# A change to a kernel

A Trainium2 kernel in raw Bass. Each change is traced through the code before it is run; then its result is given, and at the end why.

## The inputs

From the reference program:

~~~python
kernel_name = 'mk_dlrm_tower_d1_rec_r8_42eb0e'
~~~

The reference program's inputs, by name, type and shape:

~~~text
dense_ctx: float32 [512, 16]
ids: int32 [512, 39]
tbl_0: float32 [125000, 16]
tbl_1: float32 [12500, 16]
tbl_2: float32 [1250, 16]
tbl_3: float32 [1000, 16]
tbl_4: float32 [1250, 16]
tbl_5: float32 [1000, 16]
tbl_6: float32 [125000, 16]
tbl_7: float32 [1250, 16]
tbl_8: float32 [1250, 16]
tbl_9: float32 [125000, 16]
tbl_10: float32 [125000, 16]
tbl_11: float32 [12500, 16]
tbl_12: float32 [1250, 16]
tbl_13: float32 [125000, 16]
tbl_14: float32 [1000, 16]
tbl_15: float32 [125000, 16]
tbl_16: float32 [1250, 16]
tbl_17: float32 [1000, 16]
tbl_18: float32 [1250, 16]
tbl_19: float32 [1250, 16]
tbl_20: float32 [1000, 16]
tbl_21: float32 [1250, 16]
tbl_22: float32 [1000, 16]
tbl_23: float32 [125000, 16]
tbl_24: float32 [125000, 16]
tbl_25: float32 [1250, 16]
tbl_26: float32 [1250, 16]
tbl_27: float32 [125000, 16]
tbl_28: float32 [1000, 16]
tbl_29: float32 [125000, 16]
tbl_30: float32 [1250, 16]
tbl_31: float32 [1000, 16]
tbl_32: float32 [1250, 16]
tbl_33: float32 [1000, 16]
tbl_34: float32 [1250, 16]
tbl_35: float32 [125000, 16]
tbl_36: float32 [125000, 16]
tbl_37: float32 [1250, 16]
tbl_38: float32 [1250, 16]
W_top1: float32 [272, 512]
b_top1: float32 [512]
W_top2: float32 [512, 256]
b_top2: float32 [256]
W_top3: float32 [256, 1]
L0_rec_W0: float32 [1, 1521, 128]
L0_rec_W1: float32 [1, 4992, 128]
~~~

## The kernel

This version passes the check below. Parts that the changes do not touch are left out, as marked.

~~~python
from contextlib import ExitStack
import concourse.bass as bass
from concourse import mybir
F32 = mybir.dt.float32
BF16 = mybir.dt.bfloat16
F16 = mybir.dt.float16
F32R = mybir.dt.float32r
I32 = mybir.dt.int32
U8 = mybir.dt.uint8
ACT = mybir.ActivationFunctionType
ALU = mybir.AluOpType
B, M, D = 512, 39, 16
H = 128
CH = 128
NCH = B // CH
BB = 32
NB = CH // BB
GB = 8
NG = BB // GB
COLS = BB * D
P3 = 3 * M
PAIRS = M * (M + 1) // 2
NT = -(-PAIRS // 128)
FULL = NT - 1
LEFT = PAIRS - 128 * FULL
ROWS = [128] * FULL + [96]
# ... lines 27 to 39 stand in the diff
VOCAB = [125000, 12500, 1250, 1000, 1250, 1000, 125000, 1250, 1250, 125000, 125000, 12500, 1250, 125000, 1000, 125000,
         1250, 1000, 1250, 1250, 1000, 1250, 1000, 125000, 125000, 1250, 1250, 125000, 1000, 125000, 1250, 1000, 1250,
         1000, 1250, 125000, 125000, 1250, 1250]
# ... lines 43 to 48 stand in the diff
        def sb(name, shape, dt=F32):
            return ctx.enter_context(nc.sbuf_tensor(name, shape, dt))
        def bank(name):
            return ctx.enter_context(nc.psum_tensor(name, [128, 512], F32))
        def sem(name):
            return ctx.enter_context(nc.semaphore(name))
        ids_sb = sb("ids_sb", [128, NCH * M], I32)
        pair_w = sb("pair_w", [128, NT, H])
# ... lines 57 to 62 stand in the diff
        wt2 = sb("wt2", [128, M1, F2])
        bt2 = sb("bt2", [128, M2])
        wt3 = sb("wt3", [128, M2])
        dense_sb = sb("dense_sb", [DENSE, B])
        idb = sb("idb", [128, 128], BF16)
# ... lines 68 to 74 stand in the diff
        with ExitStack() as early:
            def sb_early(name, shape, dt=F32):
                return early.enter_context(nc.sbuf_tensor(name, shape, dt))
            wa = sb_early("wa", [128, NT, H])
# ... lines 79 to 81 left out
            ids_h = sb_early("ids_h", [NS, B], F16)
            eye_f = sb_early("eye_f", [NS, NS])
            eye_h = sb_early("eye_h", [NS, NS], F16)
# ... lines 85 to 101 stand in the diff
        y_sb = sb("y_sb", [1, B])
        w1_sb = sb("w1_sb", [128, M, H])
        pair_bank = [bank("pair_bank0"), bank("pair_bank1")]
        turn_bank = bank("turn_bank")
        x1_bank = bank("x1_bank")
        x1_turn_bank = bank("x1_turn_bank")
        g_bank = [bank("g_bank0"), bank("g_bank1")]
        misc_bank = bank("misc_bank")
        h1_banks = ([turn_bank] * M1, [pair_bank[0], pair_bank[1], x1_bank, misc_bank])
        h2_banks = ([turn_bank] * M2, [turn_bank, g_bank[0]])
# ... lines 112 to 117 stand in the diff
        eye_in = sem("eye_in")
# ... lines 119 to 121 left out
        tab_in = [sem(f"tab_in{n}") for n in range(len(SETS))]
        small_ids_ok = sem("small_ids_ok")
        tab_hi = sem("tab_hi")
        tab_low = sem("tab_low")
        onehot_done = sem("onehot_done")
        looked_up = sem("looked_up")
        looked_ok = sem("looked_ok")
        low_ok = sem("low_ok")
# ... lines 130 to 135 stand in the diff
        split_left = sem("split_left")
        split_mid = sem("split_mid")
        split_done = sem("split_done")
        turned = sem("turned")
        x3_a = sem("x3_a")
        x3_b = sem("x3_b")
        pair_sel = sem("pair_sel")
        sq_done = sem("sq_done")
        hi_act = sem("hi_act")
        hi_dve = sem("hi_dve")
        lo_done = sem("lo_done")
        pair_w_sum = sem("pair_w_sum")
        touched = sem("touched")
        pair_w_done = sem("pair_w_done")
        pair_w_split = sem("pair_w_split")
        xs_ones = sem("xs_ones")
        xt_done = sem("xt_done")
        xs_hi_done = sem("xs_hi_done")
# ... lines 154 to 160 stand in the diff
        x1_done = sem("x1_done")
        g_mm = sem("g_mm")
# ... lines 163 to 173 left out
        def wait(eng, s, value):
            if value > 0:
# ... lines 176 to 181 stand in the diff
        def pieces(c):
# ... lines 183 to 192 stand in the diff
        block = ctx.enter_context(nc.Block())
        @block.sync
        def _(sp):
            def spread(k):
                sp.wait_ge(xs_lo_done, k + 1)
# ... lines 198 to 203 left out
            sp.dma_start(ids_i[:, :], small_ids).then_inc(ids_t_in, 16)
            sp.dma_start(eye_f[:, :], ident_f[0:NS, 0:NS]).then_inc(eye_in, 16)
            sp.dma_start(row_id[:, :, :], row_ids).then_inc(row_id_in, 16)
            for n, (f0, w, rows) in enumerate(SETS):
# ... lines 208 to 233 stand in the diff
        @block.gpsimd
# ... lines 235 to 241 stand in the diff
                        in_offset=bass.IndirectOffsetOnAxis(ap=ids_sb[:, c * M + f:c * M + f + 1], axis=0),
                    ).then_inc(gathered[c], 16)
        @block.tensor
        def _(pe):
            def turn(c, half, to):
                pe.wait_ge(split_first_done, pieces(c))
                pe.wait_ge(split_mid, pieces(c))
# ... lines 249 to 260 stand in the diff
                pe.matmul(pair_bank[n % 2][0:ROWS[t], :], sel[:, t, 0:ROWS[t]], block_rows(k),
                          start=True, stop=True).then_inc(pair_sel, 1)
            def turn_x(k):
                wait(pe, xs_lo_done, k)
                pe.wait_ge(x3_b, k // NB + 1)
                for g in range(NG):
# ... lines 267 to 286 stand in the diff
            def contract_d(k, g):
                if g == 0:
                    pe.wait_ge(x1_rounded, k + 1)
                    pe.wait_ge(xblk_done[k % 2], SPREAD * (k // 2 + 1))
                wait(pe, g_dve if g % 2 else g_act, 2 * k + g // 2)
# ... lines 292 to 302 stand in the diff
                    pe.wait_ge(g_dve, 2 * NB * (c + 1))
                    wait(pe, y_kept, c)
                for i in range(i0, i1):
                    mm = pe.matmul(turn_bank[:, 0:CH], w1_sb[:, i, :], g_sb[:, c % 2, i, :], start=(i == 0), stop=(i == M - 1))
                if i1 == M:
                    mm.then_inc(z2_mm, 1)
# ... lines 309 to 315 left out
            def mlp1(c):
                pe.wait_ge(z2_done, c + 1)
                for m in range(M1):
                    for part in range(3):
                        mm = h1_part(c, m, part)
                    mm.then_inc(h1_mm, 1)
# ... lines 322 to 337 left out
            def mlp3(c, last=False):
                if not last:
                    pe.wait_ge(h2_done, M2 * (c + 1))
                for q in range(M2):
                    if last:
                        pe.wait_ge(h2_done, M2 * c + q + 1)
# ... lines 344 to 379 stand in the diff
                               eye_h[:, f:f + 1].to_broadcast([NS, SP]), ids_h[:, 0:CH], start=True, stop=True)
# ... lines 381 to 393 stand in the diff
                for r in range(rows):
                    pe.wait_ge(onehot_done, sum(at[2] for at in SETS[:n]) + r + 1)
                    for f in range(w):
                        mm = pe.matmul(look_bank[n][:, f * 3 * D:(f + 1) * 3 * D], onehot[n][:, r, f, :],
# ... lines 398 to 426 stand in the diff
            mlp3(NCH - 2)
            pe.wait_ge(xs_lo_done, K)
# ... lines 429 to 434 left out
            mlp2(NCH - 1, True)
            mlp3(NCH - 1, True)
        @block.vector
# ... lines 438 to 445 stand in the diff
                x = emb[:, c * M * D + f0 * D:c * M * D + f1 * D]
                dve.tensor_tensor(rest[:, fields], x, upper(x), ALU.subtract).then_inc(split_left, 1)
            def split_lo(c, f0=0, f1=M):
# ... lines 449 to 455 stand in the diff
                dve.wait_ge(small_ids_ok, n + 1)
                for r in range(rows):
# ... lines 458 to 497 stand in the diff
                dve.tensor_tensor(xs[:, k % 2, 1, :, 0:M], x_turned, xs[:, k % 2, 0, :, 0:M],
                                  ALU.subtract).then_inc(xs_lo_done, 1)
# ... lines 500 to 506 stand in the diff
                dve.tensor_copy(g_cols(k, g), g_bank[g % 2][:, 0:GC].rearrange("p (b i) -> p i b", b=GB)).then_inc(g_dve, 1)
            def relu1(c, last=False):
                for m in range(M1):
# ... lines 510 to 538 stand in the diff
                           0.0).then_inc(xblk_zero, 1)
# ... lines 540 to 542 left out
            dve.tensor_scalar(xs[:, :, 0, :, M], xs[:, :, 0, :, M].bitcast(F32), 1.0, None, ALU.add).then_inc(xs_ones, 1)
# ... lines 544 to 577 stand in the diff
            keep_g(K - 1, 3)
            relu1(NCH - 1, True)
        @block.scalar
        def _(act):
            def keep_turned(c):
                act.wait_ge(turned, 2 * c + 2)
                act.activation(x3[:, c % 2, :, D // 2:D, :].rearrange("p g d b -> p d g b"),
# ... lines 585 to 626 stand in the diff
                x_turned = misc_bank[:, 0:NG * MO].rearrange("p (g i) -> p g i", g=NG)[:, :, 0:M]
                act.activation(xs[:, k % 2, 0, :, 0:M], x_turned, ACT.Copy).then_inc(xs_hi_done, 1)
            def keep_g(k, g):
                act.wait_ge(g_mm, NG * k + g + 1)
                act.activation(g_cols(k, g), g_bank[g % 2][:, 0:GC].rearrange("p (b i) -> p i b", b=GB),
                               ACT.Copy).then_inc(g_act, 1)
            def keep_z2(c):
                act.wait_ge(z2_mm, c + 1)
                act.activation(z2[:, :], turn_bank[:, 0:CH], ACT.Copy).then_inc(z2_done, 1)
            def relu2(c, last=False):
                for m in range(M2):
                    act.wait_ge(h2_mm, M2 * c + (m + 1 if last else M2))
                    act.activation(h2[:, m, :], h2_banks[last][m][:, m * CH:(m + 1) * CH], ACT.Relu,
                                   bias=bt2[:, m:m + 1]).then_inc(h2_done, 1)
# ... lines 641 to 674 stand in the diff
                    act.wait_ge(id_spread, bank + 1)
                    cols = slice(bank * 4 * CH, min((bank + 1) * 4, NS) * CH)
                    last = act.activation(small_ids_h[:, cols], id_bank[bank][0:SP, 0:cols.stop - cols.start], ACT.Copy)
                last.then_inc(small_ids_ok, 1)
            def keep_table(n):
                act.wait_ge(tab_in[n], 32)
                f, r = SETS[n][1:]
                act.activation(tab_parts[n][:, :, :, 0, :].rearrange("p f r d -> p (f r) d"),
                               upper(tab[n][:, :, :, :].rearrange("p f r d -> p (f r d)")).rearrange("p (n d) -> p n d", d=D),
# ... lines 684 to 694 stand in the diff
            act.activation(ids_h[:, :], ids_i[:, :], ACT.Copy).then_inc(ids_t_ok, 1)
# ... lines 696 to 700 left out
# ... lines 701 to 727 stand in the diff
            keep_g(K - 1, 2)
            keep_z2(NCH - 1)
# ... lines 730 to 751 left out
    for n, (_, _, rows) in enumerate(SETS):
# ... lines 753 to 756 left out
    at = np.array(ORDER)
# ... lines 758 to 774 left out
    w1 = give("w1", x["L0_rec_W1"][0].reshape(M, H, H)[ORDER].reshape(M * H, H))
    w_top1 = give("w_top1", x["W_top1"][:2 * H])
    w_dense = give("w_dense", x["W_top1"][2 * H:])
    b_top1 = give("b_top1", x["b_top1"].reshape(M1, 128).T)
    w_top2 = give("w_top2", x["W_top2"])
    b_top2 = give("b_top2", x["b_top2"].reshape(M2, 128).T)
    w_top3 = give("w_top3", x["W_top3"].reshape(M2, 128).T)
    dense_t = give("dense_t", x["dense_ctx"].T)
    ident_f = give("ident_f", np.eye(128, dtype=np.float32))
    ident_b = give("ident_b", np.eye(128, dtype=ml_dtypes.bfloat16))
# ... lines 785 to 789 left out
~~~

## The check

Each version is built for the chip and then run in the instruction-level simulator with its race detector on. The run must end, and the outputs must be finite and agree with the reference within bounds. A version can fail by a data race, a semaphore race, a deadlock, NaN or inf, wrong values, a read of memory that it has not written, or a refusal by the build. The simulator fills memory that was never written with NaN and refuses most reads of bytes that still belong to an earlier tile.

## Change 1, to the kernel above

~~~diff
--- before.py
+++ after.py
@@ -27,13 +27,16 @@
 DVE_ROUNDS = (1, 3, 5)
 ACT_TO = [n - sum(m < n for m in DVE_ROUNDS) for n in range(NT + 1)]
 DVE_TO = [n - ACT_TO[n] for n in range(NT + 1)]
-DVE_X1_AT = 2
 LAG = 2
+LAG1 = 4
 MO = M + 1
 GC = MO * GB
 SPREAD = 16 * GB
 K = NCH * NB
+TILES = NT * K
 RING = 4
+RING2 = 8
+HOT = 5
 DENSE, F1, F2 = 16, 512, 256
 M1, M2 = F1 // 128, F2 // 128
 SP = 125
@@ -43,6 +46,7 @@
 ORDER = [f for v in (1250, 1000) for f in range(M) if VOCAB[f] == v] + [f for f in range(M) if VOCAB[f] > 1250]
 SETS = [(0, 8, 10), (8, 8, 10), (16, 9, 8)]
 NS = 25
+LOOKED = (3, 1, 1, 0)
 def build_tower(nc, ids, tables, pair_w_a, pair_w_b, touches, select, w1, w_top1, w_dense, b_top1, w_top2, b_top2, w_top3,
                 dense_t, ident_b, ident_f, small_ids, row_ids, small_tables, y):
     with ExitStack() as ctx:
@@ -57,6 +61,12 @@
         pair_w_hi = sb("pair_w_hi", [128, NT, H], F32R)
         pair_w_lo = sb("pair_w_lo", [128, FULL, H], F32R)
         sel = sb("sel", [P3, NT, 128], BF16)
+        later_ids = sb("later_ids", [SP, NCH - 2, 8, CH], F16)
+        row_id = sb("row_id", [SP, len(SETS), 10])
+        tab_parts0 = sb("tab_parts0", [SP, 8, 10, 3, D], BF16)
+        later_hot = sb("later_hot", [SP, HOT, 8, CH], BF16)
+        later_looked = sb("later_looked", [128, 8, 3, D])
+        later_low = sb("later_low", [128, 8 * D], I32)
         wt1 = sb("wt1", [128, 2, F1])
         wtd = sb("wtd", [DENSE, F1])
         bt1 = sb("bt1", [128, M1])
@@ -68,7 +78,7 @@
         idf = sb("idf", [128, 128])
         emb = sb("emb", [128, NCH * M * D])
         rest = sb("rest", [128, M * D])
-        parts = sb("parts", [128, 3, M, D], BF16)
+        parts = sb("parts", [128, D, 3, M], BF16)
         x3 = sb("x3", [P3, 2, NB * NG, D, GB], BF16)
         xs = sb("xs", [128, 2, 2, NG, MO], F32R)
         xblk = sb("xblk", [128, 2, 2, NG, GB, MO], F32R)
@@ -85,17 +95,16 @@
             small_ids_h = sb_early("small_ids_h", [SP, NS * CH], F16)
             looked = sb_early("looked", [128, NS, 3, D])
             low_word = sb_early("low_word", [128, NS * D], I32)
-            row_id = sb_early("row_id", [SP, len(SETS), 10])
             tab = [sb_early(f"tab{n}", [SP, w, rows, D]) for n, (_, w, rows) in enumerate(SETS)]
-            tab_parts = [sb_early(f"tab_parts{n}", [SP, w, rows, 3, D], BF16) for n, (_, w, rows) in enumerate(SETS)]
+            tab_parts = [tab_parts0] + [sb_early(f"tab_parts{n}", [SP, *SETS[n][1:], 3, D], BF16) for n in (1, 2)]
             onehot = [sb_early(f"onehot{n}", [SP, rows, w, CH], BF16) for n, (_, w, rows) in enumerate(SETS)]
         prod = sb("prod", [128, RING, COLS])
-        prod_hi = sb("prod_hi", [128, 2, NT, COLS], F32R)
-        prod_lo = sb("prod_lo", [128, 2, FULL, COLS], F32R)
+        prod_hi = sb("prod_hi", [128, RING2, COLS], F32R)
+        prod_lo = sb("prod_lo", [128, RING2, COLS], F32R)
         g_sb = sb("g_sb", [128, 2, MO, CH])
         x1h = sb("x1h", [H, COLS])
-        x1_hi = sb("x1_hi", [128, 2, NG * H], F32R)
-        x1_lo = sb("x1_lo", [128, 2, NG * H], F32R)
+        x1_hi = sb("x1_hi", [128, NG * H], F32R)
+        x1_lo = sb("x1_lo", [128, NG * H], F32R)
         z2 = sb("z2", [128, CH])
         h1 = sb("h1", [128, M1, CH])
         h2 = sb("h2", [128, M2, CH])
@@ -112,6 +121,7 @@
         y_bank = (turn_bank, g_bank[1])
         look_bank = [turn_bank, x1_bank, g_bank[1]]
         id_bank = look_bank + [misc_bank, pair_bank[0], pair_bank[1], g_bank[0]]
+        later_id_bank = [misc_bank, pair_bank[0], turn_bank, pair_bank[1]]
         ids_in = sem("ids_in")
         pair_w_in = sem("pair_w_in")
         row_id_in = sem("row_id_in")
@@ -130,6 +140,7 @@
         words_done = sem("words_done")
         small_in = sem("small_in")
         w1_in = sem("w1_in")
+        idf_in = sem("idf_in")
         mlp_in = sem("mlp_in")
         gathered = [sem(f"gathered{c}") for c in range(NCH)]
         split_first_done = sem("split_first_done")
@@ -154,7 +165,11 @@
         xs_lo_done = sem("xs_lo_done")
         xblk_zero = sem("xblk_zero")
         xblk_done = [sem("xblk_done0"), sem("xblk_done1")]
-        x1_mm = sem("x1_mm")
+        l1_done = sem("l1_done")
+        later_spread = sem("later_spread")
+        later_ids_ok = sem("later_ids_ok")
+        later_hot_done = sem("later_hot_done")
+        later_row = sem("later_row")
         x1_kept = sem("x1_kept")
         x1_turned = sem("x1_turned")
         x1_rounded = sem("x1_rounded")
@@ -176,6 +191,8 @@
                 eng.wait_ge(s, value)
         def upper(ap):
             return ap.bitcast(BF16).rearrange("p (n two) -> p n two", two=2)[:, :, 1]
+        def by_d(ap):
+            return ap.rearrange("p (i d) -> p d i", d=D)
         def low_bytes(ap):
             return ap.rearrange("p f r d -> p (f r d)").bitcast(U8).rearrange(
                 "p (n d four) -> p n four d", d=D, four=4)[:, :, 0:2, :]
@@ -183,10 +200,18 @@
             return c + 2
         def id_banks(n):
             return -(-(SETS[n][0] + SETS[n][1]) // 4)
+        def first_gathered(c):
+            return (0, 8, 16, NS)[LOOKED[c]]
+        def lookups(c):
+            return sum(LOOKED[:c + 1])
         def gathers(c):
-            return 16 * (M if c else M - NS)
+            return 16 * (M - first_gathered(c))
         def block_rows(k):
             return x3[:, k // NB % 2, k % NB * NG:(k % NB + 1) * NG, :, :].rearrange("p g d b -> p (g d b)")
+        def hi(n):
+            return prod_hi[0:ROWS[n % NT], n % RING2, :]
+        def lo(n):
+            return prod_lo[:, n % RING2, :] if n % NT < FULL else prod_hi[32:64, n % RING2, :]
         def g_cols(k, g):
             b0 = (k % NB) * BB + g * GB
             return g_sb[:, k // NB % 2, :, b0:b0 + GB]
@@ -208,26 +233,33 @@
                 by_p = small_tables[n].rearrange("f (p r) d -> p f (r d)", p=SP)
                 for at in (slice(0, 112), slice(112, SP)):
                     sp.dma_start(tab[n][at, :, :, :], by_p[at]).then_inc(tab_in[n], 16)
+            sp.dma_start(idb[:, :], ident_b).then_inc(small_in, 16)
+            sp.wait_ge(gathered[0], 16 * 8)
             sp.dma_start(wa[:, :, :], pair_w_a).then_inc(pair_w_in, 16)
             sp.dma_start(wb[:, :, :], pair_w_b).then_inc(pair_w_in, 16)
             sp.dma_start(touch[:, :, :], touches).then_inc(pair_w_in, 16)
             sp.dma_start(sel[:, :, :], select).then_inc(small_in, 16)
-            sp.dma_start(idb[:, :], ident_b).then_inc(small_in, 16)
-            sp.dma_start(idf[:, :], ident_f).then_inc(small_in, 16)
-            sp.wait_ge(looked_up, len(SETS))
-            sp.dma_start(w1_sb[:, :, :], w1.rearrange("(i j) h -> j i h", i=M)).then_inc(w1_in, 16)
-            sp.dma_start(wt1[:, :, :], w_top1.rearrange("(k p) n -> p k n", p=128)).then_inc(mlp_in, 16)
-            sp.dma_start(wtd[:, :], w_dense).then_inc(mlp_in, 16)
-            sp.dma_start(bt1[:, :], b_top1).then_inc(mlp_in, 16)
-            sp.dma_start(wt2[:, :, :], w_top2.rearrange("(k p) n -> p k n", p=128)).then_inc(mlp_in, 16)
-            sp.dma_start(bt2[:, :], b_top2).then_inc(mlp_in, 16)
-            sp.dma_start(wt3[:, :], w_top3).then_inc(mlp_in, 16)
-            sp.dma_start(dense_sb[:, :], dense_t).then_inc(mlp_in, 16)
+            sp.wait_ge(gathered[0], gathers(0))
+            sp.dma_start(idf[:, :], ident_f).then_inc(idf_in, 16)
             sp.wait_ge(xs_ones, 1)
             for k in range(K):
                 if k < 2:
                     sp.wait_ge(xblk_zero, 2 + k)
                 spread(k)
+                if k == 0:
+                    sp.wait_ge(touched, 1)
+                    sp.wait_ge(looked_up, len(SETS))
+                    sp.wait_ge(pair_w_sum, 1)
+                    sp.dma_start(w1_sb[:, :, :], w1.rearrange("(i j) h -> j i h", i=M)).then_inc(w1_in, 16)
+                if k == 1:
+                    sp.dma_start(wt1[:, :, :], w_top1.rearrange("(k p) n -> p k n", p=128)).then_inc(mlp_in, 16)
+                    sp.dma_start(wtd[:, :], w_dense).then_inc(mlp_in, 16)
+                    sp.dma_start(bt1[:, :], b_top1).then_inc(mlp_in, 16)
+                if k == 2:
+                    sp.dma_start(wt2[:, :, :], w_top2.rearrange("(k p) n -> p k n", p=128)).then_inc(mlp_in, 16)
+                    sp.dma_start(bt2[:, :], b_top2).then_inc(mlp_in, 16)
+                    sp.dma_start(wt3[:, :], w_top3).then_inc(mlp_in, 16)
+                    sp.dma_start(dense_sb[:, :], dense_t).then_inc(mlp_in, 16)
             sp.wait_ge(y_kept, NCH)
             sp.dma_start(y, y_sb[:, :]).then_inc(y_out, 16)
             sp.wait_ge(y_out, 16)
@@ -235,7 +267,7 @@
         def _(pool):
             pool.wait_ge(ids_in, 16)
             for c in range(NCH):
-                for f in range(0 if c else NS, M):
+                for f in range(first_gathered(c), M):
                     at = (c * M + f) * D
                     pool.indirect_dma_start(
                         out=emb[:, at:at + D], out_offset=None, in_=tables[f],
@@ -249,12 +281,12 @@
                 pe.wait_ge(split_done, pieces(c))
                 out = to[0:P3, :].bitcast(BF16).rearrange("p (d b) -> p d b", b=CH)
                 for d in range(D // 2):
-                    mm = pe.transpose(out[:, d, :], parts[:, :, :, half * D // 2 + d].rearrange("b q i -> b (q i)"),
+                    mm = pe.transpose(out[:, d, :], parts[:, half * D // 2 + d, :, :].rearrange("b q i -> b (q i)"),
                                       idb[:, :])
                 mm.then_inc(turned, 1)
-            def select_pair(k, t):
-                n = NT * k + t
-                if t == 0 and k % NB == 0:
+            def select_pair(n):
+                k, t = divmod(n, NT)
+                if n % (NT * NB) == 0:
                     pe.wait_ge(x3_a, k // NB + 1)
                     pe.wait_ge(x3_b, k // NB + 1)
                 wait(pe, sq_done, n - 1)
@@ -267,20 +299,23 @@
                     mm = pe.matmul(misc_bank[:, g * MO:g * MO + M], block_rows(k)[:, g * H:(g + 1) * H],
                                    sel[:, 0, 0:M], start=True, stop=True)
                 mm.then_inc(xt_done, 1)
-            def layer1(k, t):
-                pe.wait_ge(lo_done, NT * k + t + 1)
+            def layer1(n):
+                k, t = divmod(n, NT)
+                pe.wait_ge(lo_done, n + 1)
                 if t == 0:
                     wait(pe, x1_kept, k)
                 p = slice(0, ROWS[t])
-                mm = pe.matmul(x1_bank[:, :], pair_w_hi[p, t, :], prod_hi[p, k % 2, t, :], start=(t == 0), stop=(t == FULL))
+                mm = pe.matmul(x1_bank[:, :], pair_w_hi[p, t, :], hi(n), start=(t == 0), stop=(t == FULL))
                 if t < FULL:
-                    pe.matmul(x1_bank[:, :], pair_w_hi[p, t, :], prod_lo[p, k % 2, t, :], start=False, stop=False)
-                    pe.matmul(x1_bank[:, :], pair_w_lo[p, t, :], prod_hi[p, k % 2, t, :], start=False, stop=False)
-                else:
-                    mm.then_inc(x1_mm, 1)
+                    pe.matmul(x1_bank[:, :], pair_w_hi[p, t, :], lo(n), start=False, stop=False)
+                    mm = pe.matmul(x1_bank[:, :], pair_w_lo[p, t, :], hi(n), start=False, stop=False)
+                mm.then_inc(l1_done, 1)
             def turn_x1(k):
                 pe.wait_ge(x1_kept, k + 1)
                 wait(pe, x1_done, 2 * k)
+                c, j = divmod(k, NB)
+                if j == 1 and c + 1 < NCH and LOOKED[c + 1]:
+                    pe.wait_ge(looked_ok, lookups(c + 1))
                 for g in range(NG):
                     mm = pe.transpose(x1_turn_bank[:, g * H:(g + 1) * H], x1h[:, g * 128:(g + 1) * 128], idf[:, :])
                 mm.then_inc(x1_turned, 1)
@@ -292,11 +327,18 @@
                 out = g_bank[g % 2][:, 0:GC]
                 units = slice(g * H, (g + 1) * H)
                 b_hi, b_lo = (xblk[:, k % 2, q, g, :, :].rearrange("p b i -> p (b i)") for q in range(2))
-                pe.matmul(out, x1_hi[:, k % 2, units], b_hi, start=True, stop=False)
-                pe.matmul(out, x1_hi[:, k % 2, units], b_lo, start=False, stop=False)
+                pe.matmul(out, x1_hi[:, units], b_hi, start=True, stop=False)
+                pe.matmul(out, x1_hi[:, units], b_lo, start=False, stop=False)
                 if g % (NG // 2) == 0:
                     pe.wait_ge(x1_done, 2 * k + g // (NG // 2) + 1)
-                pe.matmul(out, x1_lo[:, k % 2, units], b_hi, start=False, stop=True).then_inc(g_mm, 1)
+                pe.matmul(out, x1_lo[:, units], b_hi, start=False, stop=True).then_inc(g_mm, 1)
+            def look_up_later(c, r0, r1):
+                for r in range(r0, r1):
+                    pe.wait_ge(later_hot_done, 10 * (c - 1) + r + 1)
+                    for f in range(8):
+                        mm = pe.matmul(x1_turn_bank[:, f * 3 * D:(f + 1) * 3 * D], later_hot[:, r % HOT, f, :],
+                                       tab_parts0[:, f, r, :, :], start=(r == 0 and f == 0), stop=(r == 9 and f == 7))
+                    mm.then_inc(later_row, 1)
             def layer2(c, i0, i1):
                 if i0 == 0:
                     pe.wait_ge(g_act, 2 * NB * (c + 1))
@@ -344,36 +386,46 @@
                     mm = pe.matmul(y_bank[last][0:1, 0:CH], wt3[:, q:q + 1], h2[:, q, :], start=(q == 0),
                                    stop=(q == M2 - 1))
                 mm.then_inc(y_mm, 1)
-            def period(k):
-                c, j = k // NB, k % NB
-                for t in range(NT):
-                    if k < K:
-                        select_pair(k, t)
-                    layer1(k - 1, t)
-                    if t == 0 and k >= 2:
-                        turn_x1(k - 2)
-                    if t >= NT - NG and k >= 2:
-                        contract_d(k - 2, t - (NT - NG))
-                    if j == 2 and c >= 1:
-                        layer2(c - 1, 3 * t, 3 * t + 3)
-                    if j == 3 and c >= 1 and t < 6:
-                        layer2(c - 1, 21 + 3 * t, 24 + 3 * t)
-                    if j == 3 and c + 1 < NCH and t == 2:
-                        wait(pe, xs_lo_done, k)
-                        turn(c + 1, 0, misc_bank)
-                    if j == 3 and c + 1 < NCH and t == 4:
-                        pe.wait_ge(x3_a, c + 2)
-                        turn(c + 1, 1, misc_bank)
-                    if j == 0 and c >= 2 and t == 2:
-                        mlp1(c - 2)
-                    if j == 0 and c >= 2 and t == 6:
-                        mlp2(c - 2)
-                    if j == 1 and c >= 2 and t == 1:
-                        mlp3(c - 2)
-                    if t == 0 and j == 3 and k < K:
-                        turn_x(k)
-                if j != 3 and k < K:
-                    turn_x(k)
+            def step(n):
+                c, j, t = n // (NT * NB), n // NT % NB, n % NT
+                m = n - LAG1
+                k, u = divmod(m, NT)
+                if u == 0 and k >= 2:
+                    contract_d(k - 2, 2)
+                if n < TILES:
+                    select_pair(n)
+                if u == 0 and k >= 2:
+                    contract_d(k - 2, 3)
+                if m >= 0:
+                    layer1(m)
+                if t == 0 and n < TILES:
+                    turn_x(n // NT)
+                if u == 0 and k >= 1:
+                    turn_x1(k - 1)
+                if u >= 5 and k >= 1:
+                    contract_d(k - 1, u - 5)
+                if n >= TILES:
+                    return
+                if j == 1 and t < 3 and c + 1 < NCH and LOOKED[c + 1]:
+                    if t == 0:
+                        wait(pe, x1_done, 2 * NB * c)
+                    look_up_later(c + 1, (0, 4, 7)[t], (4, 7, 10)[t])
+                if j == 2 and c >= 1:
+                    layer2(c - 1, 3 * t, 3 * t + 3)
+                if j == 3 and c >= 1 and t < 6:
+                    layer2(c - 1, 21 + 3 * t, 24 + 3 * t)
+                if j == 3 and c + 1 < NCH and t == 2:
+                    pe.wait_ge(xs_lo_done, n // NT + 1)
+                    turn(c + 1, 0, misc_bank)
+                if j == 3 and c + 1 < NCH and t == 4:
+                    pe.wait_ge(x3_a, c + 2)
+                    turn(c + 1, 1, misc_bank)
+                if j == 0 and c >= 2 and t == 2:
+                    mlp1(c - 2)
+                if j == 0 and c >= 2 and t == 6:
+                    mlp2(c - 2)
+                if j == 1 and c >= 2 and t == 3:
+                    mlp3(c - 2)
             pe.wait_ge(ids_t_ok, 2)
             for f in range(NS):
                 mm = pe.matmul(id_bank[f // 4][0:SP, f % 4 * CH:(f % 4 + 1) * CH],
@@ -381,13 +433,6 @@
                 if f % 4 == 3 or f == NS - 1:
                     mm.then_inc(id_spread, 1)
             for n, (f0, w, rows) in enumerate(SETS):
-                if n == len(SETS) - 1:
-                    pe.wait_ge(pair_w_in, 48)
-                    for w_pair in (wa, wb):
-                        for t in range(NT):
-                            mm = pe.matmul(x1_turn_bank[0:M, 0:H], touch[0:ROWS[t], t, :], w_pair[0:ROWS[t], t, :],
-                                           start=(w_pair is wa and t == 0), stop=(w_pair is wb and t == NT - 1))
-                    mm.then_inc(touched, 1)
                 pe.wait_ge(tab_hi, n + 1)
                 pe.wait_ge(tab_low, n + 1)
                 pe.wait_ge(small_ids_ok, n + 1)
@@ -398,29 +443,41 @@
                                        tab_parts[n][:, f, r, :, :], start=(r == 0 and f == 0),
                                        stop=(r == rows - 1 and f == w - 1))
                 mm.then_inc(looked_up, 1)
-            pe.wait_ge(small_in, 48)
+            pe.wait_ge(small_ids_ok, len(SETS))
+            pe.wait_ge(looked_ok, 1)
+            for e in range(2 * (NCH - 2)):
+                for f in range(4):
+                    mm = pe.matmul(later_id_bank[e][0:SP, f * CH:(f + 1) * CH],
+                                   eye_h[:, e % 2 * 4 + f:e % 2 * 4 + f + 1].to_broadcast([NS, SP]),
+                                   ids_h[:, (e // 2 + 1) * CH:(e // 2 + 2) * CH], start=True, stop=True)
+                mm.then_inc(later_spread, 1)
+            pe.wait_ge(pair_w_in, 48)
+            for w_pair in (wa, wb):
+                for t in range(NT):
+                    mm = pe.matmul(x1_turn_bank[0:M, 0:H], touch[0:ROWS[t], t, :], w_pair[0:ROWS[t], t, :],
+                                   start=(w_pair is wa and t == 0), stop=(w_pair is wb and t == NT - 1))
+            mm.then_inc(touched, 1)
+            pe.wait_ge(small_in, 32)
             pe.wait_ge(looked_ok, len(SETS))
+            pe.wait_ge(later_ids_ok, 2 * (NCH - 2))
             turn(0, 0, turn_bank)
             turn(0, 1, misc_bank)
-            for t in range(NT):
-                select_pair(0, t)
-            turn_x(0)
+            for n in range(LAG1):
+                step(n)
             pe.wait_ge(pair_w_split, 2)
-            for k in range(1, NB):
-                period(k)
+            pe.wait_ge(idf_in, 16)
+            for n in range(LAG1, NB * NT):
+                step(n)
             pe.wait_ge(w1_in, 16)
             pe.wait_ge(mlp_in, 16 * 7)
-            for k in range(NB, K):
-                period(k)
-            turn_x1(K - 2)
-            for t in range(NT):
-                layer1(K - 1, t)
-                if t == 1:
-                    mlp1(NCH - 2)
-                if t in (3, 4):
-                    contract_d(K - 2, t - 3)
-                if t == 5:
-                    mlp2(NCH - 2)
+            for n in range(NB * NT, TILES):
+                step(n)
+            step(TILES)
+            mlp1(NCH - 2)
+            step(TILES + 1)
+            step(TILES + 2)
+            mlp2(NCH - 2)
+            step(TILES + 3)
             contract_d(K - 2, 2)
             contract_d(K - 2, 3)
             turn_x1(K - 1)
@@ -438,8 +495,8 @@
         def _(dve):
             def split_rest(c, f0=0, f1=M):
                 fields = slice(f0 * D, f1 * D)
-                if c == 0:
-                    dve.wait_ge(words_done, len(SETS) - (f1 < M))
+                if LOOKED[c]:
+                    dve.wait_ge(words_done, lookups(c) - (f1 < M))
                 if f1 == M:
                     dve.wait_ge(gathered[c], gathers(c))
                 wait(dve, split_mid, pieces(c - 1) if c else 0)
@@ -449,7 +506,7 @@
                 fields = slice(f0 * D, f1 * D)
                 dve.wait_ge(split_left, pieces(c) - (f1 < M))
                 wait(dve, turned, 2 * c)
-                dve.tensor_tensor(parts[:, 2, f0:f1, :].rearrange("b i d -> b (i d)"), rest[:, fields], upper(rest[:, fields]),
+                dve.tensor_tensor(parts[:, :, 2, f0:f1], by_d(rest[:, fields]), by_d(upper(rest[:, fields])),
                                   ALU.subtract).then_inc(split_done, 1)
             def one_hot(n):
                 f0, w, rows = SETS[n]
@@ -458,40 +515,50 @@
                     dve.tensor_scalar(onehot[n][:, r, :, :].rearrange("p w b -> p (w b)"),
                                       small_ids_h[:, f0 * CH:(f0 + w) * CH], row_id[:, n, r:r + 1], None,
                                       ALU.is_equal).then_inc(onehot_done, 1)
-            def words(n):
+            def words(n, c=0):
                 f0, w, _ = SETS[n]
-                dve.wait_ge(looked_ok, n + 1)
-                low = low_word[:, f0 * D:(f0 + w) * D]
-                dve.scalar_tensor_tensor(low.rearrange("b (f d) -> b f d", d=D), looked[:, f0:f0 + w, 2, :], 256.0,
-                                         looked[:, f0:f0 + w, 1, :], ALU.mult, ALU.add).then_inc(low_ok, 1)
-                dve.wait_ge(low_ok, n + 1)
-                dve.tensor_tensor(emb[:, f0 * D:(f0 + w) * D].bitcast(I32).rearrange("b (f d) -> b f d", d=D),
-                                  looked[:, f0:f0 + w, 0, :].bitcast(I32), low.rearrange("b (f d) -> b f d", d=D),
+                done = lookups(c - 1) + n + 1 if c else n + 1
+                dve.wait_ge(looked_ok, done)
+                low, words_in = (later_low[:, :], later_looked) if c else (low_word[:, f0 * D:(f0 + w) * D],
+                                                                           looked[:, f0:f0 + w, :, :])
+                dve.scalar_tensor_tensor(low.rearrange("b (f d) -> b f d", d=D), words_in[:, :, 2, :], 256.0,
+                                         words_in[:, :, 1, :], ALU.mult, ALU.add).then_inc(low_ok, 1)
+                dve.wait_ge(low_ok, done)
+                at = (c * M + f0) * D
+                dve.tensor_tensor(emb[:, at:at + w * D].bitcast(I32).rearrange("b (f d) -> b f d", d=D),
+                                  words_in[:, :, 0, :].bitcast(I32), low.rearrange("b (f d) -> b f d", d=D),
                                   ALU.bitwise_or).then_inc(words_done, 1)
             def keep_turned(c, to):
                 dve.wait_ge(turned, 2 * c + 1)
                 dve.tensor_copy(x3[:, c % 2, :, 0:D // 2, :].rearrange("p g d b -> p d g b"),
                                 to[0:P3, :].bitcast(BF16).rearrange("p (d g b) -> p d g b", g=NB * NG, b=GB)).then_inc(x3_a, 1)
-            def round_hi(k, t):
-                dve.wait_ge(sq_done, NT * k + t + 1)
-                wait(dve, x1_mm, k - 1)
-                dve.tensor_copy(prod_hi[0:ROWS[t], k % 2, t, :], prod[0:ROWS[t], (NT * k + t) % RING, :]).then_inc(hi_dve, 1)
-            def take_lo(k, t):
+            def later_one_hot(c, r0, r1):
+                wait(dve, later_ids_ok, 2 * c)
+                for r in range(r0, r1):
+                    wait(dve, later_row, 10 * (c - 1) + r + 1 - HOT)
+                    dve.tensor_scalar(later_hot[:, r % HOT, :, :].rearrange("p w b -> p (w b)"),
+                                      later_ids[:, c - 1, :, :].rearrange("p w b -> p (w b)"), row_id[:, 0, r:r + 1], None,
+                                      ALU.is_equal).then_inc(later_hot_done, 1)
+            def round_hi(n):
+                k, t = divmod(n, NT)
+                dve.wait_ge(sq_done, n + 1)
+                wait(dve, l1_done, n + 1 - RING2)
+                dve.tensor_copy(hi(n), prod[0:ROWS[t], n % RING, :]).then_inc(hi_dve, 1)
+            def take_lo(n):
+                k, t = divmod(n, NT)
                 if t in DVE_ROUNDS:
                     dve.wait_ge(hi_dve, len(DVE_ROUNDS) * k + DVE_TO[t + 1])
                 else:
                     dve.wait_ge(hi_act, (NT - len(DVE_ROUNDS)) * k + ACT_TO[t + 1])
-                wait(dve, x1_mm, k - 1)
+                wait(dve, l1_done, n + 1 - RING2)
                 rows = slice(0, 128) if t < FULL else slice(32, 64)
-                dve.tensor_tensor(prod_lo[:, k % 2, t, :] if t < FULL else prod_hi[rows, k % 2, t, :], prod[rows, (NT * k + t) % RING, :],
-                                  prod_hi[rows, k % 2, t, :], ALU.subtract).then_inc(lo_done, 1)
-            def tiles(k, n0, n1):
-                for n in range(n0, n1):
-                    if k < K:
-                        if n - 1 in DVE_ROUNDS:
-                            round_hi(k, n - 1)
-                        if n >= LAG:
-                            take_lo(k, n - LAG)
+                dve.tensor_tensor(lo(n), prod[rows, n % RING, :], prod_hi[rows, n % RING2, :],
+                                  ALU.subtract).then_inc(lo_done, 1)
+            def tile(n):
+                if n < TILES + 1 and (n - 1) % NT in DVE_ROUNDS:
+                    round_hi(n - 1)
+                if LAG <= n < TILES + LAG:
+                    take_lo(n - LAG)
             def take_xs_lo(k):
                 dve.wait_ge(xs_hi_done, k + 1)
                 x_turned = misc_bank[:, 0:NG * MO].rearrange("p (g i) -> p g i", g=NG)[:, :, 0:M]
@@ -500,7 +567,7 @@
             def take_x1_lo(k):
                 dve.wait_ge(x1_rounded, k + 1)
                 for half in (slice(0, NG // 2 * H), slice(NG // 2 * H, NG * H)):
-                    dve.tensor_tensor(x1_lo[:, k % 2, half], x1_turn_bank[:, half], x1_hi[:, k % 2, half],
+                    dve.tensor_tensor(x1_lo[:, half], x1_turn_bank[:, half], x1_hi[:, half],
                                       ALU.subtract).then_inc(x1_done, 1)
             def keep_g(k, g):
                 dve.wait_ge(g_mm, NG * k + g + 1)
@@ -510,29 +577,34 @@
                     dve.wait_ge(h1_mm, M1 * c + (m + 1 if last else M1))
                     dve.tensor_scalar(h1[:, m, :], h1_banks[last][m][:, m * CH:(m + 1) * CH], bt1[:, m:m + 1], 0.0,
                                       ALU.add, ALU.max).then_inc(h1_done, 1)
-            def period(k):
-                c, j = k // NB, k % NB
-                tiles(k, 0, DVE_X1_AT)
-                if k >= 2:
-                    take_x1_lo(k - 2)
-                if j == 3 and c + 1 < NCH:
+            def step(n):
+                c, j, t = n // (NT * NB), n // NT % NB, n % NT
+                k = n // NT
+                splits = j == 3 and c + 1 < NCH
+                looks = c + 1 < NCH and LOOKED[c + 1]
+                if t == 1 and splits:
                     take_xs_lo(k)
                     split_lo(c + 1)
-                tiles(k, DVE_X1_AT, 4)
-                if j == 3 and c + 1 < NCH:
+                tile(n)
+                if t == 2 and not splits:
+                    take_xs_lo(k)
+                if t == 4 and splits:
                     keep_turned(c + 1, misc_bank)
-                tiles(k, 4, 6)
-                if j == 0 and c >= 2:
+                if t == 4 and k >= 2:
+                    keep_g(k - 2, 1)
+                if t == 5 and k >= 2:
+                    keep_g(k - 2, 3)
+                if t == 6 and k >= 1:
+                    take_x1_lo(k - 1)
+                if looks and j == 0 and t >= 2:
+                    later_one_hot(c + 1, t - 2, t - 1)
+                if looks and j == 1 and t < 5:
+                    later_one_hot(c + 1, 5 + t, 6 + t)
+                if looks and j == 1 and t == 6:
+                    words(0, c + 1)
+                if j == 0 and c >= 2 and t == 5:
                     relu1(c - 2)
-                if k >= 2:
-                    keep_g(k - 2, 1)
-                tiles(k, 6, NT + 1)
-                if k >= 2:
-                    keep_g(k - 2, 3)
-                tiles(k, NT + 1, NT + LAG)
-                if j != 3 or c + 1 == NCH:
-                    take_xs_lo(k)
-                if j == 2 and c + 1 < NCH:
+                if j == 2 and t == 6 and c + 1 < NCH:
                     split_rest(c + 1)
             def zero_xblk(parity):
                 dve.memset(xblk[:, parity, :, :, :, :].rearrange("p q g b i -> p (q g b i)").bitcast(F32),
@@ -544,34 +616,35 @@
             dve.wait_ge(row_id_in, 16)
             for n in range(len(SETS)):
                 one_hot(n)
-            dve.wait_ge(pair_w_in, 48)
-            dve.tensor_tensor(pair_w[:, :, :], wa[:, :, :], wb[:, :, :], ALU.add).then_inc(pair_w_sum, 1)
-            dve.wait_ge(pair_w_sum, 1)
-            dve.wait_ge(touched, 1)
-            dve.tensor_tensor(pair_w[0:M, 0, :], pair_w[0:M, 0, :], x1_turn_bank[0:M, 0:H],
-                              ALU.subtract).then_inc(pair_w_done, 1)
             zero_xblk(1)
             words(0)
             words(1)
             split_rest(0, 0, SETS[2][0])
             split_lo(0, 0, SETS[2][0])
+            words(2)
+            dve.wait_ge(pair_w_in, 48)
+            dve.tensor_tensor(pair_w[:, :, :], wa[:, :, :], wb[:, :, :], ALU.add).then_inc(pair_w_sum, 1)
+            split_rest(0, SETS[2][0])
+            split_lo(0, SETS[2][0])
+            dve.wait_ge(pair_w_sum, 1)
+            dve.wait_ge(touched, 1)
+            dve.tensor_tensor(pair_w[0:M, 0, :], pair_w[0:M, 0, :], x1_turn_bank[0:M, 0:H],
+                              ALU.subtract).then_inc(pair_w_done, 1)
+            keep_turned(0, turn_bank)
             dve.wait_ge(pair_w_split, 1)
             dve.scalar_tensor_tensor(pair_w_lo[:, :, :], pair_w[:, 0:FULL, :], 0.5, pair_w_hi[:, 0:FULL, :], ALU.mult,
                                      ALU.subtract)
             dve.scalar_tensor_tensor(pair_w_hi[64:96, FULL, :], pair_w[64:96, FULL, :], 0.5, pair_w_hi[64:96, FULL, :],
                                      ALU.mult, ALU.subtract).then_inc(pair_w_split, 1)
-            words(2)
-            split_rest(0, SETS[2][0])
-            split_lo(0, SETS[2][0])
-            keep_turned(0, turn_bank)
-            for k in range(NB):
-                period(k)
+            for n in range(NB * NT):
+                step(n)
             dve.wait_ge(mlp_in, 16 * 7)
-            for k in range(NB, K):
-                period(k)
-            take_x1_lo(K - 2)
+            for n in range(NB * NT, TILES):
+                step(n)
+            tile(TILES)
+            tile(TILES + 1)
+            keep_g(K - 2, 1)
             relu1(NCH - 2)
-            keep_g(K - 2, 1)
             keep_g(K - 2, 3)
             take_x1_lo(K - 1)
             keep_g(K - 1, 1)
@@ -585,42 +658,41 @@
                                misc_bank[0:P3, :].bitcast(BF16).rearrange("p (d g b) -> p d g b", g=NB * NG, b=GB),
                                ACT.Copy).then_inc(x3_b, 1)
             def split_first(c, f0=0, f1=M):
-                if c == 0:
-                    act.wait_ge(words_done, len(SETS) - (f1 < M))
+                if LOOKED[c]:
+                    act.wait_ge(words_done, lookups(c) - (f1 < M))
                 if f1 == M:
                     act.wait_ge(gathered[c], gathers(c))
                 wait(act, turned, 2 * c)
-                act.activation(parts[:, 0, f0:f1, :].rearrange("b i d -> b (i d)"),
-                               upper(emb[:, c * M * D + f0 * D:c * M * D + f1 * D]), ACT.Copy).then_inc(split_first_done, 1)
+                act.activation(parts[:, :, 0, f0:f1],
+                               by_d(upper(emb[:, c * M * D + f0 * D:c * M * D + f1 * D])), ACT.Copy).then_inc(split_first_done, 1)
             def split_second(c, f0=0, f1=M):
                 act.wait_ge(split_left, pieces(c) - (f1 < M))
                 wait(act, turned, 2 * c)
-                act.activation(parts[:, 1, f0:f1, :].rearrange("b i d -> b (i d)"),
-                               upper(rest[:, f0 * D:f1 * D]), ACT.Copy).then_inc(split_mid, 1)
-            def square(k, t):
-                n = NT * k + t
+                act.activation(parts[:, :, 1, f0:f1],
+                               by_d(upper(rest[:, f0 * D:f1 * D])), ACT.Copy).then_inc(split_mid, 1)
+            def square(n):
+                t = n % NT
                 act.wait_ge(pair_sel, n + 1)
                 wait(act, lo_done, n + 1 - RING)
                 act.activation(prod[0:ROWS[t], n % RING, :], pair_bank[n % 2][0:ROWS[t], :], ACT.Square).then_inc(sq_done, 1)
-            def round_hi(k, t):
-                act.wait_ge(sq_done, NT * k + t + 1)
-                wait(act, x1_mm, k - 1)
-                act.activation(prod_hi[0:ROWS[t], k % 2, t, :], prod[0:ROWS[t], (NT * k + t) % RING, :], ACT.Copy).then_inc(hi_act, 1)
-            def tiles(k, n0, n1):
-                for n in range(n0, n1):
-                    if k < K:
-                        if n < NT:
-                            square(k, n)
-                        if n >= 1 and n - 1 not in DVE_ROUNDS:
-                            round_hi(k, n - 1)
+            def round_hi(n):
+                act.wait_ge(sq_done, n + 1)
+                wait(act, l1_done, n + 1 - RING2)
+                act.activation(hi(n), prod[0:ROWS[n % NT], n % RING, :], ACT.Copy).then_inc(hi_act, 1)
+            def tile(n):
+                if n < TILES:
+                    square(n)
+                if n >= 1 and (n - 1) % NT not in DVE_ROUNDS:
+                    round_hi(n - 1)
             def keep_x1h(k):
-                act.wait_ge(x1_mm, k + 1)
+                act.wait_ge(l1_done, NT * (k + 1))
                 wait(act, x1_turned, k)
                 act.activation(x1h[:, :], x1_bank[:, :], ACT.Copy).then_inc(x1_kept, 1)
             def keep_x1(k):
                 act.wait_ge(x1_turned, k + 1)
-                wait(act, g_mm, NG * (k - 1))
-                act.activation(x1_hi[:, k % 2, :], x1_turn_bank[:, :], ACT.Copy).then_inc(x1_rounded, 1)
+                wait(act, g_mm, NG * k)
+                wait(act, x1_done, 2 * k)
+                act.activation(x1_hi[:, :], x1_turn_bank[:, :], ACT.Copy).then_inc(x1_rounded, 1)
             def round_xs(k):
                 act.wait_ge(xt_done, k + 1)
                 wait(act, xblk_done[k % 2], SPREAD * (k // 2))
@@ -641,34 +713,35 @@
             def keep_y(c, last=False):
                 act.wait_ge(y_mm, c + 1)
                 act.activation(y_sb[:, c * CH:(c + 1) * CH], y_bank[last][0:1, 0:CH], ACT.Copy).then_inc(y_kept, 1)
-            def period(k):
-                c, j = k // NB, k % NB
-                tiles(k, 0, 1)
-                if k >= 2:
-                    keep_x1(k - 2)
-                if j == 3 and c + 1 < NCH:
+            def step(n):
+                c, j, t = n // (NT * NB), n // NT % NB, n % NT
+                k = n // NT
+                splits = j == 3 and c + 1 < NCH
+                looks = c + 1 < NCH and LOOKED[c + 1]
+                if t == 0 and j == 0 and c >= 2:
+                    keep_z2(c - 2)
+                tile(n)
+                if t == 0:
                     round_xs(k)
-                    split_second(c + 1)
-                if j == 0 and c >= 2:
-                    keep_z2(c - 2)
-                if j == 1 and c >= 2:
+                    if splits:
+                        split_second(c + 1)
+                if t == 3 and k >= 1:
+                    keep_x1h(k - 1)
+                if t == 3 and k >= 2:
+                    keep_g(k - 2, 0)
+                if t == 3 and looks and j == 1:
+                    keep_looked_up(0, c + 1)
+                if t == 4 and k >= 2:
+                    keep_g(k - 2, 2)
+                if t == 5 and k >= 1:
+                    keep_x1(k - 1)
+                if t == 5 and splits:
+                    keep_turned(c + 1)
+                if t == 1 and j == 1 and c >= 2:
                     relu2(c - 2)
-                tiles(k, 1, 4)
-                if k >= 2:
-                    keep_g(k - 2, 0)
-                if j == 1 and c >= 2:
+                if t == 4 and j == 1 and c >= 2:
                     keep_y(c - 2)
-                tiles(k, 4, 6)
-                if j == 3 and c + 1 < NCH:
-                    keep_turned(c + 1)
-                if k >= 2:
-                    keep_g(k - 2, 2)
-                tiles(k, 6, 7)
-                keep_x1h(k - 1)
-                tiles(k, 7, NT + 1)
-                if j != 3 or c + 1 == NCH:
-                    round_xs(k)
-                if j == 2 and c + 1 < NCH:
+                if j == 2 and t == 6 and c + 1 < NCH:
                     split_first(c + 1)
             def keep_ids(n):
                 for bank in range(id_banks(n - 1) if n else 0, id_banks(n)):
@@ -684,11 +757,20 @@
                                ACT.Copy).then_inc(tab_hi, 1)
                 act.activation(tab_parts[n][:, :, :, 1:3, :].rearrange("p f r q d -> p (f r) q d"),
                                low_bytes(tab[n][:, :, :, :]), ACT.Copy).then_inc(tab_low, 1)
-            def keep_looked_up(n):
+            def keep_looked_up(n, c=0):
                 f0, w, _ = SETS[n]
-                act.wait_ge(looked_up, n + 1)
-                act.activation(looked[:, f0:f0 + w, :, :].rearrange("b f q d -> b (f q d)"),
-                               look_bank[n][:, 0:w * 3 * D], ACT.Copy).then_inc(looked_ok, 1)
+                if c:
+                    act.wait_ge(later_row, 10 * c)
+                else:
+                    act.wait_ge(looked_up, n + 1)
+                out = later_looked[:, :, :, :] if c else looked[:, f0:f0 + w, :, :]
+                act.activation(out.rearrange("b f q d -> b (f q d)"),
+                               (x1_turn_bank if c else look_bank[n])[:, 0:w * 3 * D], ACT.Copy).then_inc(looked_ok, 1)
+            def keep_later_ids():
+                for e in range(2 * (NCH - 2)):
+                    act.wait_ge(later_spread, e + 1)
+                    act.activation(later_ids[:, e // 2, e % 2 * 4:e % 2 * 4 + 4, :].rearrange("p w b -> p (w b)"),
+                                   later_id_bank[e][0:SP, :], ACT.Copy).then_inc(later_ids_ok, 1)
             act.wait_ge(eye_in, 16)
             act.activation(eye_h[:, :], eye_f[:, :], ACT.Copy).then_inc(ids_t_ok, 1)
             act.wait_ge(ids_t_in, 16)
@@ -701,27 +783,26 @@
             keep_looked_up(0)
             keep_table(2)
             keep_looked_up(1)
-            act.wait_ge(pair_w_done, 1)
-            act.activation(pair_w_hi[:, :, :], pair_w[:, :, :], ACT.Copy, scale=0.5).then_inc(pair_w_split, 1)
             split_first(0, 0, SETS[2][0])
             split_second(0, 0, SETS[2][0])
             keep_looked_up(2)
+            keep_later_ids()
             split_first(0, SETS[2][0])
             split_second(0, SETS[2][0])
+            act.wait_ge(pair_w_done, 1)
+            act.activation(pair_w_hi[:, :, :], pair_w[:, :, :], ACT.Copy, scale=0.5).then_inc(pair_w_split, 1)
             keep_turned(0)
-            tiles(0, 0, NT + 1)
-            round_xs(0)
-            for k in range(1, NB):
-                period(k)
+            for n in range(NB * NT):
+                step(n)
             act.wait_ge(mlp_in, 16 * 7)
-            for k in range(NB, K):
-                period(k)
-            keep_x1(K - 2)
+            for n in range(NB * NT, TILES):
+                step(n)
+            tile(TILES)
             keep_z2(NCH - 2)
+            keep_x1h(K - 1)
             keep_g(K - 2, 0)
+            keep_g(K - 2, 2)
             relu2(NCH - 2)
-            keep_x1h(K - 1)
-            keep_g(K - 2, 2)
             keep_x1(K - 1)
             keep_y(NCH - 2)
             keep_g(K - 1, 0)
~~~

### Trace

1. Hunks in the diff's order, with B=512, NCH=4, NB=4, NT=7, NG=4, K=16, TILES=112:
   - Constants: LAG1=4, RING2=8, HOT=5, TILES; LOOKED=(3,1,1,0), so groups 1 and 2 also look up 8 fields by one-hot.
   - Buffers: `later_ids`, `row_id`, `tab_parts0`, `later_hot`, `later_looked`, `later_low` are now permanent; `parts` is laid out by d; `prod_hi`/`prod_lo` become rings of 8 tiles; `x1_hi`/`x1_lo` become single.
   - Semaphores: `x1_mm` gives way to `l1_done`; new ones are `idf_in`, `later_spread`, `later_ids_ok`, `later_hot_done`, `later_row`.
   - SP: pair weights wait for `gathered[0]` at 128; w1 and MLP loads move into the k loop.
   - Pool: fewer gathers for c=1,2.
   - PE: `step(n)` replaces `period(k)`; `look_up_later` and the `later_spread` matmuls are new, and the touch matmuls move.
   - DVE: `step(n)`, `later_one_hot`, `words(0, c+1)`.
   - ACT: `step(n)`, `keep_later_ids`, `keep_looked_up(0, c+1)`.

2. Do the late buffers that reuse the early space get written too soon? `prod` and `prod_hi` cover bytes of `wa`, `wb`, ids and `looked`. ACT's first `square(0)` comes after `act.wait_ge(pair_w_done, 1)`, which follows `pair_w_sum` and `touched` on DVE, and after `split_first(0, SETS[2][0])` with its wait `words_done` >= 3. w1_sb's DMA waits for `looked_up` 3, `touched` 1 and `pair_w_sum` 1. The moved `row_id` and `tab_parts0`, read again later, no longer sit in the early stack. Those waits close it.

3. Is `later_id_bank` free? It uses misc_bank, pair_bank[0], turn_bank, pair_bank[1]. The first, second and fourth were id banks, read before `small_ids_ok` 3; turn_bank is `look_bank[0]`, read before `looked_ok` 1. PE waits on both. `turn(0, ...)` and the first selection come after `pe.wait_ge(later_ids_ok, 2 * (NCH - 2))`, which is 4.

4. Does the prologue block? ACT's `split_second(0,0,16)` needs `split_left` 1, from DVE after `words(1)`, which needs `looked_ok` 2, already given by ACT. DVE's `words(2)` needs `looked_ok` 3, from ACT after that. DVE's wait on `touched` needs only PE's prologue; ACT's wait on `pair_w_done` then passes. PE reaches `turn(0,0)` with `split_mid` 2 and `split_done` 2. No cycle appears.

5. The tile pipeline. PE step n does `select_pair(n)`, then `layer1(n-4)`. `layer1(n-4)` needs `lo_done` n-3, given by `take_lo(n-4)` in DVE step n-2, whose `round_hi(n-3)` needs `sq_done` n-2. `square(n)` needs `lo_done` n-3, also DVE step n-2. The ring of 8 waits for `l1_done` n-7 before writing tile n, and layer1 of tile n-8 stands at PE step n-4. The base pipeline closes.

6. The x1 path with one buffer. `contract_d(p-2, 0..1)` falls at t=2,3 of period p, its parts 2 and 3 and `turn_x1(p-1)` at t=4. `keep_x1(k)` waits for `g_mm` NG*k and `x1_done` 2k, so the previous `x1_hi` readers are finished. In the tail, steps 114 and 115 (m=110,111) give contract_d(14,0) and (14,1), and the two parts after them are written out. Counts agree.

7. The later lookup for c+1=1. DVE makes rows with
   `if looks and j == 0 and t >= 2: later_one_hot(c + 1, t - 2, t - 1)` and
   `if looks and j == 1 and t < 5: later_one_hot(c + 1, 5 + t, 6 + t)`.
   Steps 2..6 make rows 0..4; steps 7, 8, 9, 10, 11 make rows 5, 6, 7, 8, 9. Each comes after `tile(n)` in its step.
   PE consumes with `look_up_later(c + 1, (0, 4, 7)[t], (4, 7, 10)[t])`: step 7 takes rows 0..3, step 8 rows 4..6, step 9 rows 7..9. Each row waits for `later_hot_done` >= r+1, so step 9 needs 10.

8. Can DVE reach row 9 while PE stands in step 9? By then PE has issued `select_pair(0..9)`, so `pair_sel` can reach 10 and ACT's squares reach index 9, giving `sq_done` at most 10.
   - DVE step 9, row 7: `later_row` >= 3, met by PE step 7. `tile(9)`: (9-1)%7=1, so `round_hi(8)` needs `sq_done` 9. Met.
   - DVE step 10, row 8: `later_row` >= 4, met. `tile(10)`: 9%7=2, no DVE rounding; `take_lo(8)` needs the rounding of tile 8, done in step 9. Met.
   - DVE step 11, row 9: `tile(11)` comes first. (11-1)%7=3 is in `DVE_ROUNDS = (1, 3, 5)`, so `round_hi(10)` runs `dve.wait_ge(sq_done, n + 1)` with n=10, that is 11.

9. Who gives `sq_done` 11? Only `square(10)` on ACT, which waits `act.wait_ge(pair_sel, n + 1)` = 11. The eleventh `pair_sel` comes from `select_pair(10)`, in PE step 10. PE step 9 is still in `look_up_later`, whose row 9 waits for `later_hot_done` 10, which DVE gives only after `tile(11)`. The wait is a ring: PE row 9 on DVE step 11, DVE on ACT `square(10)`, ACT on PE step 10.

10. Could another order break the ring? PE's stream puts the waiting matmul ahead of step 10 in program order, and the Trainium skill has matmuls start and complete in program order, with only weight loads pulled ahead. DVE is a strict FIFO by the same skill, so row 9 cannot pass `round_hi(10)`. No other line increments `later_hot_done`, `sq_done` or `pair_sel`. The ring is certain at n=9, before any later group is split.

11. Remaining places, briefly. SP's `sp.wait_ge(gathered[0], 16 * 8)` is a partial count among 14 gathers (224 in all); which eight DMAs meet it is not fixed. It guards no read of gathered bytes and only paces loads, yet a strict check on semaphores could object. `wait(pe, x1_done, 2 * NB * c)` is 0 for c=0. `keep_looked_up(0, 1)` at ACT step 10 comes after that step's `square(10)`, so it adds nothing to the ring. The new operands are F16, F32, BF16 and I32 tensors in SBUF, with at most one PSUM source per instruction; nothing illegal is seen.

12. Ranking: the ring of steps 8 and 9 is met on every schedule in the second block of tiles. The partial gather count is only a possible objection, earlier in the run. The forecast is a hang: PE at the tenth one-hot row, DVE at `sq_done` 11, ACT at `pair_sel` 11.

Verdict before the run: it deadlocks (chance of passing: 4 in 100).

### Result

The version failed with a semaphore race.

~~~text
SemaphoreRace: SP (I-64) waits for semaphore $122 gathered0 >= 128, which can be met by Pool (I-250) (incremented it to 16), Pool (I-253) (incremented it to 32), Pool (I-256) (incremented it to 48), Pool (I-259) (incremented it to 64), Pool (I-262) (incremented it to 80), Pool (I-265) (incremented it to 96), Pool (I-268) (incremented it to 112), Pool (I-271) (incremented it to 128) and also by Pool (I-268) (incremented it to 112), Pool (I-271) (incremented it to 128), Pool (I-274) (incremented it to 144), Pool (I-277) (incremented it to 160), Pool (I-280) (incremented it to 176), Pool (I-283) (incremented it to 192), Pool (I-286) (incremented it to 208), Pool (I-289) (incremented it to 224): on hardware the wait may pass after either.
~~~

## Trying a fix

Step 11 names it: SP's `gathered0 >= 128` is eight increments of 16; Pool's fourteen, on DMAs unordered among themselves, reach 224. The repair waits for the full `gathers(0)`. Also mended: steps 8-9's row-9 ring, a late `turn_x1` guard, and a tail ring between `keep_g(K - 2, 1)` and `relu1`.

~~~diff
--- before.py
+++ after.py
@@ -235,5 +235,5 @@
                     sp.dma_start(tab[n][at, :, :, :], by_p[at]).then_inc(tab_in[n], 16)
             sp.dma_start(idb[:, :], ident_b).then_inc(small_in, 16)
-            sp.wait_ge(gathered[0], 16 * 8)
+            sp.wait_ge(gathered[0], gathers(0))
             sp.dma_start(wa[:, :, :], pair_w_a).then_inc(pair_w_in, 16)
             sp.dma_start(wb[:, :, :], pair_w_b).then_inc(pair_w_in, 16)
@@ -315,5 +315,5 @@
                 wait(pe, x1_done, 2 * k)
                 c, j = divmod(k, NB)
-                if j == 1 and c + 1 < NCH and LOOKED[c + 1]:
+                if j == 0 and c + 1 < NCH and LOOKED[c + 1]:
                     pe.wait_ge(looked_ok, lookups(c + 1))
                 for g in range(NG):
@@ -407,8 +407,8 @@
                 if n >= TILES:
                     return
-                if j == 1 and t < 3 and c + 1 < NCH and LOOKED[c + 1]:
+                if j == 1 and t < 4 and c + 1 < NCH and LOOKED[c + 1]:
                     if t == 0:
                         wait(pe, x1_done, 2 * NB * c)
-                    look_up_later(c + 1, (0, 4, 7)[t], (4, 7, 10)[t])
+                    look_up_later(c + 1, (0, 4, 7, 9)[t], (4, 7, 9, 10)[t])
                 if j == 2 and c >= 1:
                     layer2(c - 1, 3 * t, 3 * t + 3)
@@ -644,6 +644,6 @@
             tile(TILES)
             tile(TILES + 1)
+            relu1(NCH - 2)
             keep_g(K - 2, 1)
-            relu1(NCH - 2)
             keep_g(K - 2, 3)
             take_x1_lo(K - 1)
~~~

All 224 increments now precede the weight loads. Row 9 moves to PE step 10, after `select_pair(10)`, which frees DVE's `tile(11)`. `turn_x1(0)` and `turn_x1(4)` wait for `looked_ok` 4 and 5 before overwriting `x1_turn_bank`. In the tail `relu1` precedes `keep_g(K - 2, 1)`, whose `contract_d` follows `mlp2`; that `mlp2` waits on `h1_done` is likely, its lines being left out. Other left-out waits, in `spread` for instance, remain the main risk. Chance of passing: 77 in 100.

The patched version passed the check.

The pass confirms that the wait for all 224 settles the race; no run tested the other hunks alone, and the patched version was not run on a chip. It orders more than needed: the loads of `wa`, `wb`, `touch` and `sel` lose their start after eight gathers, and SP's next `gathers(0)` wait becomes redundant. A semaphore of their own for eight gathers would keep that start. The `relu1` swap rests on a left-out wait in `mlp2`.

## Why change 1 failed

By the rule for a wait for at least a count, for DMA increments like these an uncounted one is safe only if it is ordered after the wait or after the increments that the wait counted. The Trainium skill's DMA page gives the mechanism: DMAs finish independently, so later ones can fill an earlier count. Before the change SP had no such wait. Only the checker objects to this one: no gathered byte is read under it, and the readers of the loads wait for `pair_w_in` 48 and `small_in` 32.

The trace in hindsight. Step 11 found the line and the 14 gathers but closed with "a strict check on semaphores could object", and step 12 ranked this "possible objection" below the ring. It assumed that a wait guarding no data is a minor matter. The check names a semaphore race as a failure, and SP reaches this wait before any tile.

The ring of steps 8 to 10 holds on recount but was not run alone. The patched version breaks it: PE takes row 9 in step 10, after `select_pair(10)`, so ACT's `square(10)` and DVE's `tile(11)` can pass.

Steps 6 and 11 missed a third fault, also not run alone. `turn_x1(0)` can overwrite `x1_turn_bank` at PE step 11 after `x1_kept` 1, which ACT gives before `keep_looked_up(0, 1)` reads the bank. The guard `j == 1` comes a period too late; the patched version has `j == 0`.

Step 6's "Counts agree" for the tail also missed a likely second ring, not run alone. DVE's `keep_g(K - 2, 1)` waits for `g_mm` 58, which `contract_d(14, 1)` raises in `step(TILES + 3)`, and it stands before `relu1(NCH - 2)`. PE runs `mlp2(NCH - 2)`, which needs the `h1` that `relu1` writes, before that step; the wait inside `mlp2` is not printed. The patched version puts `relu1(NCH - 2)` first.

To carry over. When a change adds a wait for part of the total on a semaphore that several DMAs raise, ask of each uncounted increment whether it is ordered after the wait, or after the increments that the wait counted. If one is ordered after neither, treat the wait as a failure of this check, even if it only paces later loads.
